# Ordering of the running-max update and the exponential handshake in the attention chunk loop of a GNN kernel

A Trainium2 kernel in raw Bass, reviewed for correctness before it was run.

## The reference

~~~python
import numpy as np
import jax
import jax.numpy as jnp
def _softmax(x, axis=-1):
    return jax.nn.softmax(x, axis=axis)
def _gelu(x):
    return jax.nn.gelu(x, approximate=True)
def _silu(x):
    return jax.nn.silu(x)
def _sigmoid(x):
    return jax.nn.sigmoid(x)
def _layernorm(x, axis=-1, eps=1e-05):
    m = jnp.mean(x, axis=axis, keepdims=True)
    v = jnp.var(x, axis=axis, keepdims=True)
    return (x - m) / jnp.sqrt(v + eps)
def _scatter_add(tgt, idx, src, axis=0):
    return tgt.at[idx].add(src)
def _segment_sum(src, seg, n):
    return jax.ops.segment_sum(src, seg, n)
kernel_name = 'mk_gnn_resnorm_d2_gnn_r32_8f750e'
def setup_inputs(seed: int=0):
    np.random.seed(seed)
    _w = jnp.asarray
    def _rec_inputs():
        import jax
        import jax.numpy as jnp
        _gk = jax.random.key(seed)
        x = -0.000202 + 1 * jax.random.normal(jax.random.fold_in(_gk, 1), (3125, 64), jnp.float32)
        _s = jax.random.randint(jax.random.fold_in(_gk, 2), (50000,), 0, 3125, jnp.int32)
        _d = jax.random.randint(jax.random.fold_in(_gk, 3), (50000,), 0, 3125, jnp.int32)
        _loop = jnp.arange(3125, dtype=jnp.int32)
        src = jnp.concatenate([_s, _d, _loop])
        dst = jnp.concatenate([_d, _s, _loop])
        _o = jnp.argsort(dst, stable=True)
        src = src[_o]
        dst = dst[_o]
        return (x, src, dst)
    x, src, dst = _rec_inputs()
    def _L0_gnn_setup():
        import jax, jax.numpy as jnp
        import numpy as np
        N_NODES = 3125
        N_EDGES = 50000
        D = 64
        N_LAYERS = 3
        def _sage_conv(x, src, dst, Wl, Wr, b, n_nodes):
            msgs = x[src]
            summed = jax.ops.segment_sum(msgs, dst, num_segments=n_nodes)
            cnt = jax.ops.segment_sum(jnp.ones(src.shape[0], x.dtype), dst, num_segments=n_nodes)
            agg = summed / jnp.maximum(cnt, 1.0)[:, None]
            return agg @ Wl + x @ Wr + b
        key = jax.random.key(seed)
        k1, k2, k3, k4 = jax.random.split(key, 4)
        x = jax.random.normal(k1, (N_NODES, D), dtype=jnp.float32)
        edge_index = jax.random.randint(k2, (2, N_EDGES), 0, N_NODES, dtype=jnp.int64)
        scale = 1.0 / np.sqrt(D)
        Wl = jax.random.normal(k3, (N_LAYERS, D, D), dtype=jnp.float32) * scale
        Wr = jax.random.normal(k4, (N_LAYERS, D, D), dtype=jnp.float32) * scale
        b = jnp.zeros((N_LAYERS, D), dtype=jnp.float32)
        return {'x': x, 'edge_index': edge_index, 'Wl': Wl, 'Wr': Wr, 'b': b}
    _L0_gnn_all = _L0_gnn_setup()
    _L0_gnn_in = {k: v for k, v in _L0_gnn_all.items() if k in ('Wl', 'Wr', 'b')}
    del _L0_gnn_all
    def _L1_gnn_setup():
        import jax, jax.numpy as jnp
        import numpy as np
        N, E, L, HEADS, HID = (50000, 18750, 4, 8, 128)
        IN_C, OUT_C = (64, 64)
        D_HEAD = HID // HEADS
        def _layer_norm(x, g, b, eps=1e-05):
            m = jnp.mean(x, axis=-1, keepdims=True)
            v = jnp.mean((x - m) ** 2, axis=-1, keepdims=True)
            return (x - m) * jax.lax.rsqrt(v + eps) * g + b
        def _transformer_conv(h, src, dst, Wq, bq, Wk, bk, Wv, bv, Ws, bs, Wbeta):
            n, f = h.shape
            q = (h @ Wq.T + bq)[dst].reshape(-1, HEADS, D_HEAD)
            k = (h @ Wk.T + bk)[src].reshape(-1, HEADS, D_HEAD)
            v = (h @ Wv.T + bv)[src].reshape(-1, HEADS, D_HEAD)
            alpha = jnp.sum(q * k, axis=-1) / float(np.sqrt(D_HEAD))
            amax = jax.ops.segment_max(alpha, dst, num_segments=n)
            ex = jnp.exp(alpha - amax[dst])
            denom = jax.ops.segment_sum(ex, dst, num_segments=n)
            a = ex / (denom[dst] + 1e-16)
            out = jax.ops.segment_sum((a[:, :, None] * v).reshape(-1, f), dst, num_segments=n)
            x_r = h @ Ws.T + bs
            beta = jax.nn.sigmoid(jnp.concatenate([out, x_r, out - x_r], axis=-1) @ Wbeta.T)
            return beta * x_r + (1.0 - beta) * out
        def _forward(x, src, dst, Wi, bi, Wq, bq, Wk, bk, Wv, bv, Ws, bs, Wbeta, ln_g, ln_b, W1, b1, W2, b2, Wo, bo):
            h = jax.nn.gelu(x @ Wi.T + bi, approximate=False)
            for i in range(L):
                res = h
                h = _transformer_conv(h, src, dst, Wq[i], bq[i], Wk[i], bk[i], Wv[i], bv[i], Ws[i], bs[i], Wbeta[i])
                h = _layer_norm(h + res, ln_g[i], ln_b[i])
                res = h
                f = jax.nn.gelu(h @ W1[i].T + b1[i], approximate=False) @ W2[i].T + b2[i]
                h = f + res
            return h @ Wo.T + bo
        key = jax.random.key(seed)
        ks = jax.random.split(key, 24)
        rn = lambda k, shp, s=0.05: jax.random.normal(k, shp, jnp.float32) * s
        x = jax.random.normal(ks[0], (N, IN_C), jnp.float32)
        edge_index = jax.random.randint(ks[1], (2, E), 0, N, dtype=jnp.int64)
        return {'x': x, 'edge_index': edge_index, 'Wi': rn(ks[2], (HID, IN_C)), 'bi': jnp.zeros((HID,), jnp.float32), 'Wq': rn(ks[3], (L, HID, HID)), 'bq': jnp.zeros((L, HID), jnp.float32), 'Wk': rn(ks[4], (L, HID, HID)), 'bk': jnp.zeros((L, HID), jnp.float32), 'Wv': rn(ks[5], (L, HID, HID)), 'bv': jnp.zeros((L, HID), jnp.float32), 'Ws': rn(ks[6], (L, HID, HID)), 'bs': jnp.zeros((L, HID), jnp.float32), 'Wbeta': rn(ks[7], (L, 1, 3 * HID)), 'ln_g': jnp.ones((L, HID), jnp.float32), 'ln_b': jnp.zeros((L, HID), jnp.float32), 'W1': rn(ks[8], (L, 4 * HID, HID)), 'b1': jnp.zeros((L, 4 * HID), jnp.float32), 'W2': rn(ks[9], (L, HID, 4 * HID)), 'b2': jnp.zeros((L, HID), jnp.float32), 'Wo': rn(ks[10], (OUT_C, HID)), 'bo': jnp.zeros((OUT_C,), jnp.float32)}
    _L1_gnn_all = _L1_gnn_setup()
    _L1_gnn_in = {k: v for k, v in _L1_gnn_all.items() if k in ('Wi', 'bi', 'Wq', 'bq', 'Wk', 'bk', 'Wv', 'bv', 'Ws', 'bs', 'Wbeta', 'ln_g', 'ln_b', 'W1', 'b1', 'W2', 'b2', 'Wo', 'bo')}
    del _L1_gnn_all
    return {'x': x, 'src': src, 'dst': dst, 'L0_gnn_Wl': _L0_gnn_in['Wl'], 'L0_gnn_Wr': _L0_gnn_in['Wr'], 'L0_gnn_b': _L0_gnn_in['b'], 'L1_gnn_Wi': _L1_gnn_in['Wi'], 'L1_gnn_bi': _L1_gnn_in['bi'], 'L1_gnn_Wq': _L1_gnn_in['Wq'], 'L1_gnn_bq': _L1_gnn_in['bq'], 'L1_gnn_Wk': _L1_gnn_in['Wk'], 'L1_gnn_bk': _L1_gnn_in['bk'], 'L1_gnn_Wv': _L1_gnn_in['Wv'], 'L1_gnn_bv': _L1_gnn_in['bv'], 'L1_gnn_Ws': _L1_gnn_in['Ws'], 'L1_gnn_bs': _L1_gnn_in['bs'], 'L1_gnn_Wbeta': _L1_gnn_in['Wbeta'], 'L1_gnn_ln_g': _L1_gnn_in['ln_g'], 'L1_gnn_ln_b': _L1_gnn_in['ln_b'], 'L1_gnn_W1': _L1_gnn_in['W1'], 'L1_gnn_b1': _L1_gnn_in['b1'], 'L1_gnn_W2': _L1_gnn_in['W2'], 'L1_gnn_b2': _L1_gnn_in['b2'], 'L1_gnn_Wo': _L1_gnn_in['Wo'], 'L1_gnn_bo': _L1_gnn_in['bo']}
def reference(x, src, dst, L0_gnn_Wl, L0_gnn_Wr, L0_gnn_b, L1_gnn_Wi, L1_gnn_bi, L1_gnn_Wq, L1_gnn_bq, L1_gnn_Wk, L1_gnn_bk, L1_gnn_Wv, L1_gnn_bv, L1_gnn_Ws, L1_gnn_bs, L1_gnn_Wbeta, L1_gnn_ln_g, L1_gnn_ln_b, L1_gnn_W1, L1_gnn_b1, L1_gnn_W2, L1_gnn_b2, L1_gnn_Wo, L1_gnn_bo):
    import jax
    import jax.numpy as jnp
    def _L0_gnn_ref(x, edge_index, Wl, Wr, b):
        import jax, jax.numpy as jnp
        import numpy as np
        N_NODES = 3125
        N_EDGES = 50000
        D = 64
        N_LAYERS = 3
        def _sage_conv(x, src, dst, Wl, Wr, b, n_nodes):
            msgs = x[src]
            summed = jax.ops.segment_sum(msgs, dst, num_segments=n_nodes)
            cnt = jax.ops.segment_sum(jnp.ones(src.shape[0], x.dtype), dst, num_segments=n_nodes)
            agg = summed / jnp.maximum(cnt, 1.0)[:, None]
            return agg @ Wl + x @ Wr + b
        src, dst = (edge_index[0], edge_index[1])
        n = x.shape[0]
        h = x
        for i in range(N_LAYERS - 1):
            h = _sage_conv(h, src, dst, Wl[i], Wr[i], b[i], n)
            h = jax.nn.relu(h)
        h = _sage_conv(h, src, dst, Wl[-1], Wr[-1], b[-1], n)
        return h
    def _L1_gnn_ref(x, edge_index, Wi, bi, Wq, bq, Wk, bk, Wv, bv, Ws, bs, Wbeta, ln_g, ln_b, W1, b1, W2, b2, Wo, bo):
        import jax, jax.numpy as jnp
        import numpy as np
        N, E, L, HEADS, HID = (50000, 18750, 4, 8, 128)
        IN_C, OUT_C = (64, 64)
        D_HEAD = HID // HEADS
        def _layer_norm(x, g, b, eps=1e-05):
            m = jnp.mean(x, axis=-1, keepdims=True)
            v = jnp.mean((x - m) ** 2, axis=-1, keepdims=True)
            return (x - m) * jax.lax.rsqrt(v + eps) * g + b
        def _transformer_conv(h, src, dst, Wq, bq, Wk, bk, Wv, bv, Ws, bs, Wbeta):
            n, f = h.shape
            q = (h @ Wq.T + bq)[dst].reshape(-1, HEADS, D_HEAD)
            k = (h @ Wk.T + bk)[src].reshape(-1, HEADS, D_HEAD)
            v = (h @ Wv.T + bv)[src].reshape(-1, HEADS, D_HEAD)
            alpha = jnp.sum(q * k, axis=-1) / float(np.sqrt(D_HEAD))
            amax = jax.ops.segment_max(alpha, dst, num_segments=n)
            ex = jnp.exp(alpha - amax[dst])
            denom = jax.ops.segment_sum(ex, dst, num_segments=n)
            a = ex / (denom[dst] + 1e-16)
            out = jax.ops.segment_sum((a[:, :, None] * v).reshape(-1, f), dst, num_segments=n)
            x_r = h @ Ws.T + bs
            beta = jax.nn.sigmoid(jnp.concatenate([out, x_r, out - x_r], axis=-1) @ Wbeta.T)
            return beta * x_r + (1.0 - beta) * out
        def _forward(x, src, dst, Wi, bi, Wq, bq, Wk, bk, Wv, bv, Ws, bs, Wbeta, ln_g, ln_b, W1, b1, W2, b2, Wo, bo):
            h = jax.nn.gelu(x @ Wi.T + bi, approximate=False)
            for i in range(L):
                res = h
                h = _transformer_conv(h, src, dst, Wq[i], bq[i], Wk[i], bk[i], Wv[i], bv[i], Ws[i], bs[i], Wbeta[i])
                h = _layer_norm(h + res, ln_g[i], ln_b[i])
                res = h
                f = jax.nn.gelu(h @ W1[i].T + b1[i], approximate=False) @ W2[i].T + b2[i]
                h = f + res
            return h @ Wo.T + bo
        src, dst = (edge_index[0], edge_index[1])
        return _forward(x, src, dst, Wi, bi, Wq, bq, Wk, bk, Wv, bv, Ws, bs, Wbeta, ln_g, ln_b, W1, b1, W2, b2, Wo, bo)
    edge_index = jnp.stack([src, dst])
    x = _layernorm(x + _L0_gnn_ref(x, edge_index, L0_gnn_Wl, L0_gnn_Wr, L0_gnn_b), axis=-1)
    x = _layernorm(x + _L1_gnn_ref(x, edge_index, L1_gnn_Wi, L1_gnn_bi, L1_gnn_Wq, L1_gnn_bq, L1_gnn_Wk, L1_gnn_bk, L1_gnn_Wv, L1_gnn_bv, L1_gnn_Ws, L1_gnn_bs, L1_gnn_Wbeta, L1_gnn_ln_g, L1_gnn_ln_b, L1_gnn_W1, L1_gnn_b1, L1_gnn_W2, L1_gnn_b2, L1_gnn_Wo, L1_gnn_bo), axis=-1)
    return x
_drawn_inputs = setup_inputs
def setup_inputs(seed=0):
    import zlib
    import numpy as np
    out = dict(_drawn_inputs(seed))
    spreads = {'L0_gnn_b': (0.0, 0.1),
     'L1_gnn_bi': (0.0, 0.1),
     'L1_gnn_bq': (0.0, 0.8),
     'L1_gnn_bk': (0.0, 0.8),
     'L1_gnn_bv': (0.0, 0.1),
     'L1_gnn_bs': (0.0, 0.1),
     'L1_gnn_ln_g': (1.0, 0.2),
     'L1_gnn_ln_b': (0.0, 0.1),
     'L1_gnn_b1': (0.0, 0.1),
     'L1_gnn_b2': (0.0, 0.1),
     'L1_gnn_bo': (0.0, 0.1)}
    factors = {'L1_gnn_Wk': 2.859}
    for name, (base, spread) in spreads.items():
        noise = np.random.default_rng([zlib.crc32(name.encode()), seed]).standard_normal(out[name].shape)
        drawn = base * np.exp(spread * noise) if base else spread * noise
        out[name] = jnp.asarray(drawn.astype(out[name].dtype))
    for name, factor in factors.items():
        out[name] = (out[name] * factor).astype(out[name].dtype)
    return out
~~~

## The kernel before

This version failed with a data race:

~~~text
RaceCondition: Single-core race (core 0)
WRITE(score) without proper synchronization with prior op READ(score) which is DVE instruction #2080, but this WRITE is only synchronized with DVE instructions through #2079.
Prior Instruction I-2360 : DVE TensorTensor out=[dt.float32@delta_set:[[72, 128], [1, 72]]] in=[dt.float32@score_set:[[72, 128], [1, 72]], dt.float32@top_set:[[8, 128], [1, 8], [0, 9]]] op=AluOpType.subtract  update:S[d_ready]++1
Current Instruction I-2361 : DVE TensorCopy out=[dt.float32@score_set+8:[[72, 128], [9, 8]]] in=[dt.float32@top_set:[[8, 128], [1, 8]]] 
~~~

Parts that the change does not touch are left out, as marked.

~~~python
from contextlib import ExitStack
import concourse.bass as bass
from concourse import mybir
ALU = mybir.AluOpType
ACT = mybir.ActivationFunctionType
AX = mybir.AxisListType
F32 = mybir.dt.float32
BF16 = mybir.dt.bfloat16
I32 = mybir.dt.int32
P = 128
DEBUG = False
def build(nc, t_in, out, dbg=None):
    N, D = t_in["x"].shape
    E = t_in["src"].shape[0]
    HID = t_in["wqkvs"].shape[1]
    LS, LT = t_in["wlr"].shape[0], t_in["wqkvs"].shape[0]
    FF = t_in["w1t"].shape[2]
    HEADS = 8
    DH = HID // HEADS
    VW = DH + 1
    KV = HID + HEADS * VW
    FC = FF // P
    T = -(-N // P)
    NP = T * P
    LAST = N - (T - 1) * P
    DUMMY = NP
    CH = 8
    CH_LOG = 3
    NB = 4
    GMAX = T + E // CH + NB
    EJ = -(-E // P)
    EL = E - (P - 1) * EJ
    JB = next(j for j in range(32, 0, -1) if EJ % (2 * j) == 0)
    DEG_CLAMP = 4095.0
    NEG = -1.0e30
    W_LOADS = 16 * (2 + LT + 2 + 1 + 6 + 2)
    ctx = ExitStack()
    with ctx:
        def sb(name, shape, dt=F32):
            return ctx.enter_context(nc.sbuf_tensor(name, shape, dt))
        def ps(name):
            return ctx.enter_context(nc.psum_tensor(name, [P, 512], F32))
        def sem(name):
            return ctx.enter_context(nc.semaphore(name))
        def dram(name, shape, dt=F32):
            return nc.dram_tensor(name, shape, dt, kind="Internal").ap()
# ... lines 47 to 157 left out
        names = """const_pool const_dve dst_free dst_ld src_ld zero_st hot_ready hot_used hist_done
            pre_ready pre_done nat_ready nat_st nat_ld nat_ldb nat_turned rec_ready rec_st pos_ld deg_ready degT_done
            cnt_ready base_done meta_ready run_ready raw_in ids_ready ids_stored xgath xgot
            chunk_done gathered x_ready x_st w_ld w_free catp catt catc mm_done y_free
            out_ready out_st past_wait ones_ready b1_done b1_used w1_ld kv_ready kv_st d_ready e_done z_ready z_done var_ready std_done h1_ready h1_turned h1T_ready f1_done g_done f2_done hs_ready hs_turned hT_ready proj_done x1_ready x1_turned xT_ready hi_done hi_ready gelu_done fvar_ready fstd_done dbg_s""".split()
        S = {n: sem(n) for n in names}
        raw_ld = [sem(f"raw_ld{u}") for u in range(NB)]
# ... lines 165 to 299 left out
                scatter(layer, xtab, xp, S["x_ready"], S["x_st"], layer)
            gather(LS - 1, xtab, xs)
            store(kvtab, kvn, S["kv_ready"], S["kv_st"], 0)
            with pool.Fori(LS, LS + LT - 1) as layer:
                gather(layer, kvtab, kv)
                scatter(layer, kvtab, kvn, S["kv_ready"], S["kv_st"], layer - (LS - 1))
            gather(LS + LT - 1, kvtab, kv)
            for t in range(T):
                pool.wait_ge(S["out_ready"], t + 1)
                m = P if t < T - 1 else LAST
                pool.indirect_dma_start(out, bass.IndirectOffsetOnAxis(ap=posn[0:m, t, 0:1], axis=0),
                                        y_all[0:m, t, :], None).then_inc(S["out_st"], 16)
        @block.vector
        def _(dve):
            nc.vector.memset(dst_i, -1).then_inc(S["dst_free"], 1)
            nc.vector.memset(zeros[:, :], 0.0).then_inc(S["const_dve"], 1)
            nc.vector.memset(floors[:, 0:LS - 1], 0.0)
            nc.vector.memset(floors[:, LS - 1:LS], -3.0e38)
            dve.wait_ge(S["const_pool"], 4)
            nc.vector.tensor_scalar(ident[:, :], diff_i[:, :], 0.0, None, ALU.is_equal)
            nc.vector.tensor_scalar(upper[:, :], diff_i[:, :], 0.0, None, ALU.is_gt)
            nc.vector.tensor_copy(iota64[:, :], iota64_i[:, :])
            nc.vector.tensor_copy(iota8[:, :], iota64_i[:, 0:CH])
            nc.vector.tensor_copy(nodekey[:, :], nodekey_i[:, :])
            dve.wait_ge(S["dst_ld"], 32)
            nc.vector.tensor_scalar(dhi_i, dst_i, 6, None, ALU.arith_shift_right)
            dve.drain()
            nc.vector.tensor_copy(dhi, dhi_i)
            nc.vector.tensor_scalar(dst_i, dst_i, 63, None, ALU.bitwise_and)
            dve.drain()
            nc.vector.tensor_copy(dlo, dst_i)
            dve.drain().then_inc(S["const_dve"], 1)
            with dve.Fori(0, EJ // (2 * JB)) as i:
                for u in range(2):
                    wait_count(dve, S["hot_used"], 2 * i + (u + 1))
                    grid = iota64[:, :].unsqueeze(1).to_broadcast((P, JB, 64))
                    for hot, half in ((hot_hi, dhi), (hot_lo, dlo)):
                        ins = nc.vector.tensor_tensor(
                            hot[u], grid,
                            half[:, bass.ds(i * (2 * JB) + u * JB, JB)].unsqueeze(2).to_broadcast((P, JB, 64)),
                            ALU.is_equal)
                    ins.then_inc(S["hot_ready"], 1)
            dve.wait_ge(S["hist_done"], 1)
            nc.vector.tensor_copy(deg_nat[:, :], p_hist[0:64, 0:64])
            nc.vector.tensor_reduce(rowsum[:, 0:1], p_hist[0:64, 0:64], AX.X, ALU.add).then_inc(S["pre_ready"], 1)
            dve.drain()
            nc.vector.tensor_scalar(key_nat[:, :], deg_nat[:, :], DEG_CLAMP, 4096.0, ALU.min, ALU.mult)
            dve.drain()
            nc.vector.tensor_tensor(key_nat[:, :], key_nat[:, :], nodekey[:, :], ALU.add)
            dve.wait_ge(S["pre_done"], 1)
            nc.vector.tensor_copy(rowsum[:, 1:2], p_y[0:64, 0:1])
            dve.drain()
            nc.vector.tensor_tensor_scan(off_nat[:, :], deg_nat[:, :], zeros[0:64, 0:64], rowsum[:, 1:2], ALU.add, ALU.add)
            dve.drain()
            nc.vector.tensor_tensor(off_nat[:, :], off_nat[:, :], deg_nat[:, :], ALU.subtract).then_inc(S["nat_ready"], 1)
            dve.wait_ge(S["nat_ldb"], 16)
            dve.wait_ge(S["nat_turned"], 3)
            nc.vector.tensor_copy(nat_col[:, :, :].rearrange("p c t -> p (c t)"), p_t[:, 0:3 * T])
            dve.drain()
            for t in range(T):
                if t:
                    dve.drain()
                nc.vector.tensor_scalar(greater, keys_bc, nat_col[:, 0, t:t + 1], 0.0, ALU.is_gt, ALU.add,
                                        accum_out=rank_f[:, t:t + 1])
            nc.vector.tensor_copy(rec[:, :, 0], node_i[:, :])
            nc.vector.tensor_copy(rec[:, :, 1], nat_col[:, 1, :])
            nc.vector.tensor_copy(rec[:, :, 2], nat_col[:, 2, :])
            nc.vector.tensor_copy(rec[:, :, 3], node_i[:, :])
            dve.drain()
            nc.vector.tensor_copy(rank_i[:, :], rank_f[:, :])
            dve.drain().then_inc(S["rec_ready"], 1)
            dve.wait_ge(S["pos_ld"], 16)
            nc.vector.tensor_copy(off_pos[:, :], posn[:, :, 1])
            nc.vector.tensor_copy(deg_pos[:, :], posn[:, :, 2])
            dve.drain().then_inc(S["deg_ready"], 1)
            nc.vector.tensor_scalar(inv_cnt[:, :], deg_pos[:, :], 1.0, None, ALU.max)
            dve.drain()
            nc.vector.reciprocal(inv_cnt[:, :], inv_cnt[:, :])
            dve.wait_ge(S["degT_done"], 1)
            nc.vector.tensor_reduce(chunks_f[0:T, 0:1], p_t[0:T, 0:P], AX.X, ALU.max)
            dve.drain()
            nc.vector.tensor_scalar(chunks_i[0:T, 0:1], chunks_f[0:T, 0:1], float(CH - 1), float(CH), ALU.add, ALU.max)
            dve.drain()
            nc.vector.tensor_scalar(chunks_i[0:T, 1:2], chunks_i[0:T, 0:1], CH_LOG, None, ALU.arith_shift_right)
            dve.drain()
            nc.vector.tensor_copy(chunks_f[0:T, 1:2], chunks_i[0:T, 1:2])
            dve.drain().then_inc(S["cnt_ready"], 1)
            dve.wait_ge(S["base_done"], 1)
            nc.vector.tensor_copy(meta[0:1, 0:T + 1], p_y[0:1, 0:T + 1])
            nc.vector.tensor_scalar(meta_i[0:1, 0:1], p_y[0:1, T:T + 1], float(NB - 1), None, ALU.add)
            dve.drain()
            nc.vector.tensor_scalar(meta[0:1, T:T + 1], meta_i[0:1, 0:1], -NB, None, ALU.bitwise_and)
            dve.drain().then_inc(S["meta_ready"], 1)
            dve.wait_ge(S["meta_ready"], 1)
            with dve.Fori(0, T) as t:
                dve.drain()
                nc.vector.tensor_copy(left[:, :], deg_pos[:, bass.ds(t, 1)])
                with dve.Fori(base(dve, t), base(dve, t + 1)) as g:
                    u = g % NB
                    wait_count(dve, S["raw_in"], g + 1)
                    dve.drain()
                    nc.vector.tensor_scalar(valid[:, :], iota8[:, :], left[:, 0:1], None, ALU.is_lt)
                    nc.vector.tensor_scalar(rawf[:, :], raw[:, bass.ds(u, 1), :], -float(DUMMY), None, ALU.add)
                    dve.drain()
                    nc.vector.tensor_scalar(left[:, :], left[:, :], -float(CH), None, ALU.add)
                    nc.vector.tensor_tensor(rawf[:, :], rawf[:, :], valid[:, :], ALU.mult)
                    wait_count(dve, S["ids_stored"], g + 1)
                    dve.drain()
                    nc.vector.tensor_scalar(ids_out[:, bass.ds(u, 1), :], rawf[:, :], float(DUMMY), None, ALU.add).then_inc(S["ids_ready"], 1)
            dve.wait_ge(S["xgath"], 16 * T)
            nc.vector.tensor_copy(xp.rearrange("p t d -> p (t d)"), x0[:, :, :].rearrange("p t d -> p (t d)"))
            total = chunk_total(dve)
            with dve.Fori(0, LS) as layer:
                with dve.Fori(0, T) as t:
                    dve.drain()
                    nc.vector.memset(agg[:, :], 0.0)
                    with dve.Fori(base(dve, t), base(dve, t + 1)) as g:
                        wait_count(dve, S["gathered"], layer * total + g + 1)
                        dve.drain()
                        nc.vector.tensor_reduce(part[:, :], xs[:, bass.ds(g % NB, 1), :, :].rearrange("p u s d -> p d (u s)"),
                                                AX.X, ALU.add).then_inc(S["chunk_done"], 1)
                        dve.drain()
                        nc.vector.tensor_tensor(agg[:, :], agg[:, :], part[:, :], ALU.add)
                    n = layer * T + t
                    dve.drain()
                    nc.vector.tensor_scalar(cat[:, 0:D], agg[:, :], inv_cnt[:, bass.ds(t, 1)], None, ALU.mult)
                    nc.vector.tensor_copy(cat[:, D:2 * D], xp[:, bass.ds(t, 1), :])
                    dve.drain().then_inc(S["catp"], 1)
                    wait_count(dve, S["mm_done"], n + 1)
                    nc.vector.tensor_tensor(part[:, :], p_y[:, 0:D], bl_bc[:, bass.ds(layer, 1), :], ALU.add)
                    dve.drain()
                    nc.vector.tensor_scalar(xp[:, bass.ds(t, 1), :], part[:, :], floors[:, bass.ds(layer, 1)], None, ALU.max)
                    dve.drain().then_inc(S["x_ready"], 1)
            dve.drain()
            flat = x0[:, :, :].rearrange("p t d -> p (t d)")
            nc.vector.tensor_tensor(flat, flat, xp.rearrange("p t d -> p (t d)"), ALU.add)
            dve.drain()
            for t in range(T):
                nc.vector.bn_stats(stats[:, :], x0[:, t, :])
                dve.drain()
                nc.vector.bn_aggr(mv[:, t, :], stats[:, :])
                dve.drain()
            nc.vector.tensor_scalar(std[:, :], mv[:, :, 1], 1e-5, None, ALU.add)
            dve.drain().then_inc(S["var_ready"], 1)
            dve.wait_ge(S["std_done"], 1)
            nc.vector.reciprocal(rstd[:, :], std[:, :])
            dve.drain()
            for t in range(T):
                nc.vector.tensor_scalar(x0[:, t, :], x0[:, t, :], mv[:, t, 0:1], rstd[:, t:t + 1], ALU.subtract, ALU.mult)
            dve.drain()
            nc.vector.memset(kvn[:, :, :], 1.0)
            dve.wait_ge(S["b1_done"], 1)
            nc.vector.tensor_copy(b1_all[:, :], p_t2[:, 0:LT * FC]).then_inc(S["b1_used"], 1)
            def project(t, layer, n):
                def add(dst, c, src=None):
                    bias = bqkvs_bc[:, bass.ds(layer, 1), c * HID:(c + 1) * HID]
                    return nc.vector.tensor_tensor(dst, p_q[:, c * HID:(c + 1) * HID], bias, ALU.add)
                wait_count(dve, S["proj_done"], n + 1)
                add(tmp[:, :], 0)
                add(kvn[:, bass.ds(t, 1), 0:HID], 1)
                vals = kvn[:, bass.ds(t, 1), HID:KV].rearrange("p a (h w) -> p (a h) w", w=VW)[:, :, 0:DH]
                nc.vector.tensor_tensor(vals, p_q[:, 2 * HID:3 * HID].rearrange("p (h w) -> p h w", w=DH),
                                        bqkvs_bc[:, bass.ds(layer, 1), 2 * HID:3 * HID].rearrange("p a (h w) -> p (a h) w", w=DH), ALU.add)
                add(r_all[:, bass.ds(t, 1), :], 3)
                dve.drain()
                nc.vector.tensor_scalar(q_all[:, bass.ds(t, 1), :], tmp[:, :], float(DH) ** -0.5, None, ALU.mult)
                dve.drain().then_inc(S["kv_ready"], 1)
            with dve.Fori(0, T) as t:
                dve.drain()
                nc.vector.tensor_copy(xs1[:, :], x0[:, bass.ds(t, 1), :]).then_inc(S["x1_ready"], 1)
                wait_count(dve, S["hi_done"], t + 1)
                nc.vector.tensor_tensor(y[:, :], p_y[:, 0:HID], bi_bc[:, :], ALU.add).then_inc(S["hi_ready"], 1)
                wait_count(dve, S["gelu_done"], t + 1)
                nc.vector.tensor_copy(h_all[:, bass.ds(t, 1), :], hs[:, :])
                project(t, 0, t)
            def attend(t, layer):
                dve.drain()
                nc.vector.tensor_copy(q_t[:, :], q_all[:, bass.ds(t, 1), :])
                nc.vector.memset(score[:, :, CH], NEG)
                nc.vector.memset(acc[:, :], 0.0)
                with dve.Fori(base(dve, t), base(dve, t + 1)) as g:
                    q = (layer + LS) * total + g
                    ql = layer * total + g
                    u = g % NB
                    wait_count(dve, S["gathered"], q + 1)
                    dve.drain()
                    nc.vector.tensor_tensor(prod[:, :, :], kv[:, bass.ds(u, 1), :, 0:HID].rearrange("p u s d -> p (u s) d"),
                                            q_t[:, :].unsqueeze(1).to_broadcast((P, CH, HID)), ALU.mult)
                    nc.vector.tensor_scalar(empty[:, :], ids[:, bass.ds(u, 1), :], float(DUMMY), NEG, ALU.is_equal, ALU.mult)
                    dve.drain()
                    nc.vector.tensor_reduce(score[:, :, 0:CH].rearrange("p h s -> p s h"),
                                            prod[:, :, :].rearrange("p s (h d) -> p s h d", d=DH), AX.X, ALU.add)
                    dve.drain()
                    nc.vector.tensor_tensor(score[:, :, 0:CH], score[:, :, 0:CH],
                                            empty[:, :].unsqueeze(1).to_broadcast((P, HEADS, CH)), ALU.add)
                    dve.drain()
                    nc.vector.tensor_reduce(top[:, :], score[:, :, :], AX.X, ALU.max)
                    dve.drain()
                    nc.vector.tensor_tensor(delta[:, :, :], score[:, :, :],
                                            top[:, :].unsqueeze(2).to_broadcast((P, HEADS, CH + 1)), ALU.subtract).then_inc(S["d_ready"], 1)
                    nc.vector.tensor_copy(score[:, :, CH], top[:, :])
                    wait_count(dve, S["e_done"], ql + 1)
                    nc.vector.tensor_tensor(wv[:, 0:CH, :].rearrange("p s (h w) -> p s h w", w=VW),
                                            kv[:, bass.ds(u, 1), :, HID:KV].rearrange("p u s (h w) -> p (u s) h w", w=VW),
                                            expo[:, :, 0:CH].rearrange("p h s -> p s h").unsqueeze(3).to_broadcast((P, CH, HEADS, VW)),
                                            ALU.mult).then_inc(S["chunk_done"], 1)
                    nc.vector.tensor_tensor(wv[:, CH, :].rearrange("p (h w) -> p h w", w=VW),
                                            acc[:, :].rearrange("p (h w) -> p h w", w=VW),
                                            expo[:, :, CH:CH + 1].to_broadcast((P, HEADS, VW)), ALU.mult)
                    dve.drain()
                    nc.vector.tensor_reduce(acc[:, :], wv[:, :, :].rearrange("p s f -> p f s"), AX.X, ALU.add)
                dve.drain()
            def finish(t, layer, n):
                accw = acc[:, :].rearrange("p (h w) -> p h w", w=VW)
                nc.vector.tensor_scalar(rden[:, :], accw[:, :, DH], 1e-16, None, ALU.add)
                nc.vector.tensor_copy(tri[:, HID:2 * HID], r_all[:, bass.ds(t, 1), :])
                dve.drain()
                nc.vector.reciprocal(rden[:, :], rden[:, :])
                dve.drain()
                nc.vector.tensor_tensor(tri[:, 0:HID].rearrange("p (h w) -> p h w", w=DH), accw[:, :, 0:DH],
                                        rden[:, :].unsqueeze(2).to_broadcast((P, HEADS, DH)), ALU.mult)
                dve.drain()
                nc.vector.tensor_tensor(tri[:, 2 * HID:3 * HID], tri[:, 0:HID], tri[:, HID:2 * HID], ALU.subtract)
                dve.drain()
                nc.vector.tensor_tensor(triw[:, :], tri[:, :], wbeta_bc[:, bass.ds(layer, 1), :], ALU.mult)
                dve.drain()
                nc.vector.tensor_reduce(gate[:, 0:1], triw[:, :], AX.X, ALU.add)
                dve.drain().then_inc(S["z_ready"], 1)
                wait_count(dve, S["z_done"], n + 1)
                nc.vector.tensor_scalar(gate[:, 2:3], gate[:, 1:2], 1.0, None, ALU.add)
                dve.drain()
                nc.vector.reciprocal(gate[:, 2:3], gate[:, 2:3])
                dve.drain()
                nc.vector.tensor_scalar(gate[:, 3:4], gate[:, 2:3], -1.0, None, ALU.mult)
                dve.drain()
                nc.vector.scalar_tensor_tensor(out=y[:, :], in0=tri[:, 2 * HID:3 * HID], scalar=gate[:, 3:4], in1=tri[:, 0:HID],
                                               op0=ALU.mult, op1=ALU.add)
                dve.drain()
                nc.vector.tensor_tensor(y[:, :], y[:, :], h_all[:, bass.ds(t, 1), :], ALU.add)
                dve.drain()
                norm(y, n + 1)
                nc.vector.tensor_scalar(tmp[:, :], y[:, :], mv[:, 0, 0:1], rstd[:, 0:1], ALU.subtract, ALU.mult)
                dve.drain()
                nc.vector.tensor_tensor(tmp[:, :], tmp[:, :], lng_bc[:, bass.ds(layer, 1), :], ALU.mult)
                dve.drain()
                nc.vector.tensor_tensor(h1[:, :], tmp[:, :], lnb_bc[:, bass.ds(layer, 1), :], ALU.add)
                dve.drain().then_inc(S["h1_ready"], 1)
                wait_count(dve, S["f2_done"], n + 1)
                nc.vector.tensor_tensor(tmp[:, :], p_f2[:, 0:HID], b2_bc[:, bass.ds(layer, 1), :], ALU.add)
                dve.drain()
                nc.vector.tensor_tensor(hs[:, :], tmp[:, :], h1[:, :], ALU.add)
                dve.drain().then_inc(S["hs_ready"], 1)
            def norm(v, count):
                nc.vector.bn_stats(stats[:, :], v[:, :])
                dve.drain()
                nc.vector.bn_aggr(mv[:, 0, :], stats[:, :])
                dve.drain()
                nc.vector.tensor_scalar(std[:, 0:1], mv[:, 0, 1:2], 1e-5, None, ALU.add)
                dve.drain().then_inc(S["var_ready"], 1)
                wait_count(dve, S["std_done"], count + 1)
                nc.vector.reciprocal(rstd[:, 0:1], std[:, 0:1])
                dve.drain()
            with dve.Fori(0, LT - 1) as layer:
                with dve.Fori(0, T) as t:
                    n = layer * T + t
                    attend(t, layer)
                    finish(t, layer, n)
                    nc.vector.tensor_copy(h_all[:, bass.ds(t, 1), :], hs[:, :])
                    project(t, layer + 1, n + T)
            with dve.Fori(0, T) as t:
                n = (LT - 1) * T + t
                attend(t, LT - 1)
                finish(t, LT - 1, n)
                wait_count(dve, S["proj_done"], n + T + 1)
                nc.vector.tensor_tensor(xs1[:, :], p_q[:, 0:D], bo_bc[:, :], ALU.add)
                dve.drain()
                nc.vector.tensor_tensor(xs1[:, :], xs1[:, :], x0[:, bass.ds(t, 1), :], ALU.add)
                dve.drain()
                nc.vector.bn_stats(stats[:, :], xs1[:, :])
                dve.drain()
                nc.vector.bn_aggr(mv[:, 0, :], stats[:, :])
                dve.drain()
                nc.vector.tensor_scalar(std[:, 0:1], mv[:, 0, 1:2], 1e-5, None, ALU.add)
                dve.drain().then_inc(S["fvar_ready"], 1)
                wait_count(dve, S["fstd_done"], t + 1)
                nc.vector.reciprocal(rstd[:, 0:1], std[:, 0:1])
                dve.drain()
                nc.vector.tensor_scalar(y_all[:, bass.ds(t, 1), :], xs1[:, :], mv[:, 0, 0:1], rstd[:, 0:1], ALU.subtract, ALU.mult)
                dve.drain().then_inc(S["out_ready"], 1)
        @block.scalar
        def _(act):
            act.wait_ge(S["meta_ready"], 1)
            act.sem_inc(S["ids_stored"], NB)
            with act.Fori(0, T) as t:
                act.drain()
                nc.scalar.activation(run_at[:, :], off_pos[:, bass.ds(t, 1)], ACT.Copy)
                with act.Fori(base(act, t), base(act, t + 1)) as g:
                    wait_count(act, S["ids_stored"], g + 1)
                    act.drain()
                    nc.scalar.activation(run_i[:, bass.ds(g % NB, 1), :], run_at[:, :], ACT.Copy).then_inc(S["run_ready"], 1)
                    nc.scalar.activation(run_at[:, :], run_at[:, :], ACT.Copy, bias=float(CH))
            with act.Fori(0, LS) as layer:
                with act.Fori(0, T) as t:
                    n = layer * T + t
                    wait_count(act, S["catt"], n + 1)
                    nc.scalar.copy(catT[:, :], p_t[:, 0:P]).then_inc(S["catc"], 1)
            act.wait_ge(S["var_ready"], 1)
            nc.scalar.activation(std[:, :], std[:, :], ACT.Sqrt)
            act.drain().then_inc(S["std_done"], 1)
            def copy_state(n):
                wait_count(act, S["hs_turned"], n + 1)
                nc.scalar.copy(hT[:, :], p_t[:, 0:P])
                act.drain().then_inc(S["hT_ready"], 1)
            with act.Fori(0, T) as t:
                wait_count(act, S["x1_turned"], t + 1)
                nc.scalar.copy(xT[:, :], p_t[0:D, 0:P]).then_inc(S["xT_ready"], 1)
                wait_count(act, S["hi_ready"], t + 1)
                nc.scalar.activation(hs[:, :], y[:, :], ACT.Gelu)
                act.drain()
                act.sem_inc(S["gelu_done"], 1)
                act.sem_inc(S["hs_ready"], 1)
                copy_state(t)
            act.wait_ge(S["b1_used"], 1)
            total = chunk_total(act)
            with act.Fori(0, LT) as layer:
                act.drain()
                nc.scalar.copy(b1[:, :], b1_all[:, bass.ds(layer * FC, FC)])
                with act.Fori(0, T) as t:
                    n = layer * T + t
                    with act.Fori(base(act, t), base(act, t + 1)) as g:
                        wait_count(act, S["d_ready"], layer * total + g + 1)
                        nc.scalar.activation(expo[:, :, :], delta[:, :, :], ACT.Exp)
                        act.drain().then_inc(S["e_done"], 1)
                    wait_count(act, S["z_ready"], n + 1)
                    nc.scalar.activation(gate[:, 1:2], gate[:, 0:1], ACT.Exp, scale=-1.0)
                    act.drain().then_inc(S["z_done"], 1)
                    wait_count(act, S["var_ready"], n + 2)
                    nc.scalar.activation(std[:, 0:1], std[:, 0:1], ACT.Sqrt)
                    act.drain().then_inc(S["std_done"], 1)
                    wait_count(act, S["h1_turned"], n + 1)
                    nc.scalar.copy(h1T[:, :], p_t2[:, 0:P])
                    act.drain().then_inc(S["h1T_ready"], 1)
                    wait_count(act, S["f1_done"], n + 2)
                    for c in range(FC):
                        nc.scalar.activation(gT[:, c, :], p_f1[:, c * P:(c + 1) * P], ACT.Gelu, bias=b1[:, c:c + 1])
                    act.drain().then_inc(S["g_done"], 1)
                    copy_state(n + T)
                    with act.If(layer == LT - 1):
                        wait_count(act, S["fvar_ready"], t + 1)
                        nc.scalar.activation(std[:, 0:1], std[:, 0:1], ACT.Sqrt)
                        act.drain().then_inc(S["fstd_done"], 1)
        @block.tensor
        def _(pe):
            pe.wait_ge(S["const_dve"], 2)
            zb = zeros[:, 0:32].bitcast(BF16)
            pe.sem_inc(S["hot_used"], 2)
            nc.tensor.matmul(p_hist[0:64, 0:64], zb, zb, start=True, stop=False)
            with pe.Fori(0, EJ // (2 * JB)) as i:
                for u in range(2):
                    wait_count(pe, S["hot_ready"], 2 * i + (u + 1))
                    for j in range(JB):
                        mm = nc.tensor.matmul(p_hist[0:64, 0:64], hot_hi[u][:, j, :], hot_lo[u][:, j, :], start=False, stop=False)
                    mm.then_inc(S["hot_used"], 1)
            nc.tensor.matmul(p_hist[0:64, 0:64], zb, zb, start=False, stop=True).then_inc(S["hist_done"], 1)
            pe.wait_ge(S["pre_ready"], 1)
            nc.tensor.matmul(p_y[0:64, 0:1], upper[0:64, 0:64], rowsum[:, 0:1], start=True, stop=True).then_inc(S["pre_done"], 1)
            pe.wait_ge(S["nat_ld"], 48)
            for i in range(3):
                nc.tensor.transpose(p_t[:, i * T:(i + 1) * T], nat_row[:, i, :], ident[0:T, 0:T]).then_inc(S["nat_turned"], 1)
            pe.wait_ge(S["deg_ready"], 1)
            nc.tensor.transpose(p_t[0:T, 0:P], deg_pos[:, :], ident[:, :]).then_inc(S["degT_done"], 1)
            pe.wait_ge(S["cnt_ready"], 1)
            nc.tensor.matmul(p_y[0:1, 0:T + 1], chunks_f[0:T, 1:2], upper[0:T, 0:T + 1], start=True, stop=True).then_inc(S["base_done"], 1)
            pe.wait_ge(S["w_ld"], W_LOADS)
            with pe.Fori(0, LS) as layer:
                with pe.Fori(0, T) as t:
                    n = layer * T + t
                    wait_count(pe, S["catp"], n + 1)
                    nc.tensor.transpose(p_t[:, 0:P], cat[:, :], ident[:, :]).then_inc(S["catt"], 1)
                    wait_count(pe, S["catc"], n + 1)
                    nc.tensor.matmul(p_y[:, 0:D], catT[:, :], wlr[:, bass.ds(layer, 1), :], start=True, stop=True).then_inc(S["mm_done"], 1)
            nc.tensor.transpose(p_t2[:, 0:LT * FC], b1_row[:, :], ident[0:LT * FC, 0:LT * FC]).then_inc(S["b1_done"], 1)
            def state_out(layer, n):
                wait_count(pe, S["hs_ready"], n + 1)
                nc.tensor.transpose(p_t[:, 0:P], hs[:, :], ident[:, :]).then_inc(S["hs_turned"], 1)
                wait_count(pe, S["hT_ready"], n + 1)
                nc.tensor.matmul(p_q[:, :], hT[:, :], wqkvs[:, bass.ds(layer, 1), :], start=True, stop=True).then_inc(S["proj_done"], 1)
            with pe.Fori(0, T) as t:
                wait_count(pe, S["x1_ready"], t + 1)
                nc.tensor.transpose(p_t[0:D, 0:P], xs1[:, :], ident[:, :]).then_inc(S["x1_turned"], 1)
                wait_count(pe, S["xT_ready"], t + 1)
                nc.tensor.matmul(p_y[:, 0:HID], xT[:, :], wi[:, :], start=True, stop=True).then_inc(S["hi_done"], 1)
                state_out(0, t)
            def feed_forward(n):
                wait_count(pe, S["h1_ready"], n + 1)
                nc.tensor.transpose(p_t2[:, 0:P], h1[:, :], ident[:, :]).then_inc(S["h1_turned"], 1)
                wait_count(pe, S["h1T_ready"], n + 1)
                for c in range(FC):
                    mm = nc.tensor.matmul(p_f1[:, c * P:(c + 1) * P], w1[:, c * P:(c + 1) * P], h1T[:, :], start=True, stop=True)
                mm.then_inc(S["f1_done"], 1)
                wait_count(pe, S["g_done"], n + 1)
            def feed_forward_out(layer):
# ... lines 702 to 720 left out
def kernel(**inputs):
# ... lines 722 to 742 left out
    for name, v in given.items():
        v = np.ascontiguousarray(v)
        arrays["in_" + name] = v
        t_in[name] = nc.dram_tensor("in_" + name, v.shape, mb.dt.from_np(v.dtype), kind="ExternalInput").ap()
    out = nc.dram_tensor("out_0", a["x"].shape, mb.dt.float32, kind="ExternalOutput").ap()
    dbg = nc.dram_tensor("dbg", (256, 128, 8), mb.dt.int32, kind="ExternalOutput").ap() if DEBUG else None
# ... lines 749 to 752 left out
~~~

## The change

The kernel runs a three-layer SAGE block and a four-layer graph transformer over degree-sorted node tiles, with hand-written semaphores between engines. In `attend`, each chunk of eight neighbours updates a streaming softmax whose running maximum sits in column `CH` of `score`. The change makes the vector engine wait for ScalarE's exponential before it stores the new maximum there. That wait already follows from the subtract that reads `score`, so it orders the store behind the read without an extra drain.

~~~diff
--- before.py
+++ after.py
@@ -496,10 +496,10 @@
                     nc.vector.tensor_reduce(top[:, :], score[:, :, :], AX.X, ALU.max)
                     dve.drain()
                     nc.vector.tensor_tensor(delta[:, :, :], score[:, :, :],
                                             top[:, :].unsqueeze(2).to_broadcast((P, HEADS, CH + 1)), ALU.subtract).then_inc(S["d_ready"], 1)
+                    wait_count(dve, S["e_done"], ql + 1)
                     nc.vector.tensor_copy(score[:, :, CH], top[:, :])
-                    wait_count(dve, S["e_done"], ql + 1)
                     nc.vector.tensor_tensor(wv[:, 0:CH, :].rearrange("p s (h w) -> p s h w", w=VW),
                                             kv[:, bass.ds(u, 1), :, HID:KV].rearrange("p u s (h w) -> p (u s) h w", w=VW),
                                             expo[:, :, 0:CH].rearrange("p h s -> p s h").unsqueeze(3).to_broadcast((P, CH, HEADS, VW)),
                                             ALU.mult).then_inc(S["chunk_done"], 1)
~~~

## The check

The check is the build for the chip, then a run in the instruction-level simulator with its race detector on. The run must end, and the outputs must be finite and agree with the reference within bounds. The ways it can end:

A. it passes
B. a data race: two accesses to the same memory (SBUF, PSUM or DRAM) that nothing orders, a PSUM bank conflict among them
C. a semaphore race: a wait that different increments can meet, or an increment or clear that is not ordered with a wait and can change what the wait sees
D. deadlock or hang: instructions wait on each other for ever, whether the build finds the cycle, the simulator stops, or the run times out
E. NaN or inf turns up in an output or on the way
F. wrong values: finite, but they differ from the reference by more than the check allows
G. a read of memory that was never written or still holds another tile's data, or an access out of bounds
H. the build refuses the kernel: no space, an operand or instruction that the hardware rules do not allow, or a check of the builder such as low-precision accumulation
I. the chip stops the program with an error

## The review, before the run

**The reported pair.** The subtract reads all of `score` and raises `d_ready`. ScalarE runs `Exp` only after `wait_count(act, S["d_ready"], layer * total + g + 1)`, and `act.drain().then_inc(S["e_done"], 1)` follows. VectorE now passes `wait_count(dve, S["e_done"], ql + 1)` before it writes `score[:, :, CH]`. The chain subtract → `d_ready` → Exp → `e_done` → copy covers instruction #2080, provided the detector carries order through another engine.

**Counts.** `d_ready` and `e_done` each rise once per chunk, `ql = layer * total + g`, and both sides run `LT * total` chunks. The subtract is issued before the wait, and Exp does not need the copy, so the move creates no cycle.

**Rest of the chunk loop, which has not run past this point.**
- `delta` is rewritten only after the previous `e_done`.
- `expo` is rewritten after a `d_ready` whose subtract follows drains behind both `wv` products.
- `top` is read by the copy and rewritten after several drains.
- `acc` and `wv` have a drain before the reduce, and the next trip starts with one.
- `chunk_done` rides on the last reader of `kv`. The earlier `prod` and `empty` reads of `kv` and `ids` are already drained.
- `total` is rounded up to a multiple of `NB`, so `u = g % NB` agrees with the global chunk number.

**`finish`, `norm`, `project`.** Each dependent VectorE pair has a drain between its members.
- `tmp`, `y`, `mv`, `rstd`, `gate` and `tri` are all reused behind drains.
- `var_ready` and `std_done` start at 1 from the first layernorm, so `n + 2` is right on both sides.
- `hs` is overwritten after `proj_done`, which follows PE's transpose of it.
- `hs_ready` is raised first by ScalarE, `T` times, then by VectorE. VectorE's first increment follows `proj_done` of the last input tile, so the two sources do not mix.

**PSUM.**
- `p_t2` is rewritten after `h1T_ready`, `p_f1` after `g_done`, and `p_q` and `p_f2` after VectorE's drained reads.
- The four products in `p_f1` share one bank, each with `start=True, stop=True`. The Trainium skill's PSUM page says a first matmul clears status bits and not data, so finished columns survive.

**Weights.** VectorE has no direct wait on `w_ld`. PE waits for `W_LOADS` and VectorE then waits for `mm_done`. The factor `2 + LT + 2 + 1 + 6 + 2` fits two packed weights, `LT` for w2, `wi` and `wo`, `b1_row`, and eight broadcasts.

**Tables.** `kvn[t]` is rewritten after chunks of the current layer arrive. This is safe if the omitted `gather` waits for `kv_st`. The `scatter` helper is the one already used in the SAGE layers, and its round index `layer - (LS - 1)` runs 1 to `LT - 1`, which matches `kv_ready`.

**Numerics.**
- An empty slot scores −1e30 and its exponential is 0 once a real maximum exists.
- Padding rows give exponentials of 1, which should meet a zero dummy row, and the 1e-16 keeps the denominator nonzero.
- The first chunk's old-max column gives exp(−1e30 − top) = 0 against a zero `acc`.
- `y = out − beta*(out − x_r)` matches the reference, as do the residuals and both layernorms.

**Least trusted place.** ScalarE waits `wait_count(act, S["f1_done"], n + 2)`, while the visible PE code raises `f1_done` once per tile. This needs one earlier increment in omitted code. It is plausible as a credit for the first `w1` load, like the `hot_used` and `ids_stored` credits, because `w1` is a single buffer reloaded per layer. Without it the run hangs at the first feed-forward. Second is the omitted gating of the `ids` reload: SAGE on VectorE never read `ids`, and `attend` does.

Chances: A 0.68, B 0.11, C 0.02, D 0.07, E 0.02, F 0.06, G 0.02, H 0.01, I 0.01.

Forecast: A

## The result

The version passed the check.

## Why

**The reported pair.** In the version before, the store `nc.vector.tensor_copy(score[:, :, CH], top[:, :])` came straight after the subtract that reads all of `score`. The race report says the store was "only synchronized with DVE instructions through #2079", while the read is #2080. Program order on VectorE was not enough for the detector.

Now `wait_count(dve, S["e_done"], ql + 1)` stands between the two. The order runs through ScalarE:
- The subtract raises `d_ready`.
- ScalarE passes `wait_count(act, S["d_ready"], layer * total + g + 1)` and runs Exp.
- `act.drain().then_inc(S["e_done"], 1)` follows.

Both sides count `layer * total + g + 1`, and each semaphore rises once per chunk in the visible code. For chunk 0 of layer 0 VectorE needs `e_done` at 1, which in the visible code only Exp of that chunk supplies. The two runs differ only in this move, so it removed the reported race. They also show that the detector carries order through another engine.

**Why the move costs no correctness elsewhere.** Exp reads `delta` and not `score`, so it does not need the store, and the wait closes no cycle. The products that read `expo` still come after the same wait. The copy's value is next read by `tensor_reduce(top[:, :], score[:, :, :], AX.X, ALU.max)` in the next trip, behind that trip's drains. The same drains keep `top` from being rewritten under the copy.

**Slips that would have broken it (not run).**
- A wait for `ql` instead of `ql + 1` would be met by the previous chunk's Exp. The store would again be unordered with the current subtract, and `expo` would be read too early.
- One starting credit on `e_done` would do the same, as such credits do by design on `hot_used`.
- `d_ready` raised by an instruction before the subtract would cut the chain at its first link.

**The rest of the loop.** `delta` is rewritten only after the previous `e_done`. `expo` is rewritten only after a later `d_ready`, whose subtract lies behind drains that follow both `wv` products. `acc` is read by the last product, drained, then rewritten by the reduce. `chunk_done` rides on the last read of `kv`, and the reads for `prod` and `empty` are drained by then.

**The credit on `f1_done`.** ScalarE waits for `n + 2`, so its last wait, at n = `LT * T - 1`, needs `LT * T + 1`. The visible PE code raises the semaphore once per call of `feed_forward`; the calls are left out, and one per tile and layer gives `LT * T`. The run ended, so if that is the number of calls and `wait_count` waits for at least the given count, lines left out add at least one more increment.

**Not settled.** The first report does not show whether the old order could have given a wrong number, only that the detector found no synchronization that ordered the pair. A plain `dve.drain()` before the store, with the wait left in its old place, should order it too, but that is not run. The bodies of `gather`, `store`, `scatter` and `wait_count` are left out, so their part rests on the pass alone.

## On a chip

The real Exp, Gelu and Sqrt tables have a numeric error: the Trainium skill's "ScalarE: Activation LUTs" page reports up to 165 ULP measured for exp and 58 for sqrt over [1,2). Nothing shown says whether the simulator models those tables. The ordering itself rests on semaphores and drains in the code, but no chip run is shown.

## The review in hindsight

The forecast was right. The deciding step was "The chain subtract → `d_ready` → Exp → `e_done` → copy covers instruction #2080, provided the detector carries order through another engine." It named every link and stated a condition that the printed code could not close; the pass closed it.

The review then checked that "Exp does not need the copy", which rules out a cycle from moving a wait upwards. It also went through the rest of the loop as code that had not been proved by the earlier run.

Its least trusted place, `f1_done` with `n + 2`, was a fair doubt: one increment per tile falls one short, and the review gave both a plausible explanation and the hang that would follow without it. No real flaw shows.

## What to carry to other kernels

When two instructions on one engine touch the same bytes, program order alone may not satisfy the race detector; the failing run here rejected a read followed directly by a write on VectorE. Where a round trip through another engine is meant to order the pair, check that the read itself, a later compute instruction on its engine or a drain behind it raises the first semaphore, that the other engine waits for it before it raises the second, and that no earlier increment can meet the waited count. When a wait is moved earlier, check that the other engine does not need anything issued between the old place and the new one.
